# A change to a kernel

A Trainium2 kernel in raw Bass. Each change is traced through the code before it is run; then its result is given, and at the end why.

## The kernel

This version passes the check below. Parts that the changes do not touch are left out, as marked.

~~~python
import math
from contextlib import ExitStack
import numpy as np
import concourse.bass as bass
from concourse import mybir
F32 = mybir.dt.float32
F32R = mybir.dt.float32r
BF16 = mybir.dt.bfloat16
I32 = mybir.dt.int32
U32 = mybir.dt.uint32
ALU = mybir.AluOpType
ACT = mybir.ActivationFunctionType
# ... lines 13 to 15 left out
D = 512
KD = D // P
NT = T // P
BT = 4
NB = NT // BT
BW = BT * P
# ... lines 22 to 28 left out
        self.eng, self.sem, self.n = eng, sem, 0
# ... lines 30 to 34 left out
    def link(self, instruction):
        self.step(instruction)
        self.wait()
# ... lines 38 to 40 left out
    def sem(self, name):
        self.sems.append(self.nc.alloc_semaphore(name=name))
        return self.sems[-1]
# ... lines 44 to 53 left out
class Norm:
    def __init__(self, k, name, scope, n_blocks=NB, stats=None):
# ... lines 56 to 61 left out
        self.half = scope.enter_context(nc.sbuf_tensor(f"{name}_half", [P, n_blocks, BT], F32))
# ... lines 63 to 65 left out
    def vector_stats(self, chain, b, x, tile_loaded=None):
        v = chain.eng
        for t in range(BT):
            if tile_loaded is not None:
                v.wait_ge(tile_loaded[t], 16)
            chain.step(v.bn_stats(self.stats[:, b, t, :], x[:, t, :]))
# ... lines 72 to 79 left out
    def vector_rstd(self, chain, b):
        v = chain.eng
        v.wait_ge(self.std_ready, b + 1)
        chain.link(v.reciprocal(self.r0[:, b, :], self.std[:, b, :]))
        chain.link(v.tensor_tensor(self.half[:, b, :], self.r0[:, b, :], self.r0[:, b, :], ALU.mult))
        chain.link(v.tensor_tensor(self.half[:, b, :], self.half[:, b, :], self.var[:, b, :], ALU.mult))
        chain.link(v.tensor_scalar(self.half[:, b, :], self.half[:, b, :], -0.5, 1.5, ALU.mult, ALU.add))
        chain.link(v.tensor_tensor(self.rstd[:, b, :], self.r0[:, b, :], self.half[:, b, :], ALU.mult))
# ... lines 88 to 90 left out
def make_identity(pool, ident, blank_sem, done_sem):
    pool.memset(ident, 0.0).then_inc(blank_sem, 1)
    pool.wait_ge(blank_sem, 1)
    pool.affine_select(out=ident, in_=ident, compare_op=ALU.not_equal, fill=1.0, base=0,
                       pattern=[[-1, P]], channel_multiplier=1).then_inc(done_sem, 1)
def stage_qkv(k, x, wqkv, ident, values, qk_hi, qk_lo):
    nc = k.nc
    with ExitStack() as s:
        def sb(name, shape, dt=F32):
            return s.enter_context(nc.sbuf_tensor(name, shape, dt))
# ... lines 101 to 133 left out
        part = lambda i: slice(i * D, (i + 1) * D)
        quarter = lambda g: slice(g * P, (g + 1) * P)
        k.clear_past()
        with nc.Block() as block:
# ... lines 138 to 163 left out
            def _(pool):
                make_identity(pool, ident, blank, ident_ready)
            @block.scalar
            def _(act):
                def high_rows(b, c):
# ... lines 169 to 172 left out
                    act.activation(xT_hi[:, b % 2, c, :], p_turn[:, n % 2, :], ACT.Copy).then_inc(xT_hi_ready, 1)
                def high_quarter(g):
                    act.wait_ge(w_first[g], 16)
                    act.activation(w_hi[:, :, quarter(g)], raw(0)[:, :, quarter(g)], ACT.Copy).then_inc(w_first_hi, 1)
                def high_weights(i):
                    act.wait_ge(w_loaded, 16 * i)
                    act.activation(w_hi[:, :, part(i)], raw(i), ACT.Copy).then_inc(w_hi_ready, 1)
# ... lines 180 to 188 left out
                for b in range(NB):
                    if 1 <= b < NB - 1:
                        norm.scalar_root(act, b + 1)
                    for i in range(PER):
# ... lines 193 to 200 left out
                        if i < NQK:
# ... lines 202 to 204 left out
                            act.activation(hi[:, q % NS, :], p_mm[:, n % 4, :], ACT.Copy).then_inc(hi_ready, 1)
                        else:
                            t = b * BT + i - NQK
                            act.activation(values[:, t, :], p_mm[:, n % 4, :], ACT.Copy).then_inc(v_ready, 1)
# ... lines 209 to 254 left out
            def _(pe):
                def turn(b, c):
# ... lines 257 to 261 left out
                    for t in range(BT):
                        m = pe.transpose(p_turn[:, n % 2, t * P:(t + 1) * P], x_in[:, b * BT + t, c * P:(c + 1) * P], ident)
# ... lines 264 to 267 left out
                for b in range(NB):
                    if b >= 1:
                        pe.wait_ge(xT_lo_ready, (b + 1) * KD)
                    for i in range(PER):
# ... lines 272 to 284 left out
                        for p, (c, xs, ws) in enumerate(parts):
# ... lines 286 to 297 left out
def stage_attention(k, ident, values, qk_hi, qk_lo, shift_rows, heads_out, x, resid, wo):
# ... lines 299 to 307 left out
    last_step = [m for m, (j, kt) in enumerate(steps) if kt == (j + 1) * BT - 1]
    NSTEP = len(steps)
    DIAGONAL = [m for m, (j, kt) in enumerate(steps) if kt >= j * BT]
# ... lines 311 to 334 left out
    fill_at = {(kind, m, x if kind == "row" else 0): at for at, (kind, m, x) in enumerate(fill_order)}
    pair_at = {(kind, m, x if kind == "row" else 0): at for at, (kind, m, x) in enumerate(pair_order)}
    STRIDE = -(-(len(pair_order) - 1) // NRING) * NRING
    with ExitStack() as s:
        def sb(name, shape, dt=F32):
            return s.enter_context(nc.sbuf_tensor(name, shape, dt))
# ... lines 341 to 355 left out
        p_out = s.enter_context(nc.psum_tensor("b_p_out", [P, BW], F32))
# ... lines 357 to 399 left out
        def bank(kind, m, x=0, filling=False):
            return (fill_at if filling else pair_at)[kind, m, x] % NRING
        def load_first(eng, stack, offset, j):
            at = slice(j * BW, (j + 1) * BW)
# ... lines 404 to 408 left out
        with nc.Block() as block:
# ... lines 410 to 440 left out
            def _(sp):
                def load_stacks(n, i):
                    for h in range(HPAIR):
                        for part, (q, kk) in enumerate(((qk_hi, qk_hi), (qk_hi, qk_lo), (qk_lo, qk_hi))):
                            dst = slice(part * HD, (part + 1) * HD)
# ... lines 446 to 456 left out
                def pair(n, i, next_loads):
# ... lines 458 to 470 left out
                    else:
                        sp.wait_ge(v_ready, NPAIR)
                        sp.dma_start(values[:, 0:KD, :], wo).then_inc(wo_loaded, 16)
                        for b in range(NB):
                            sp.dma_start(resid[:, place_of(b):place_of(b) + BT, :], rows(x)[:, b * BT:(b + 1) * BT, :]).then_inc(x_loaded, 16)
# ... lines 476 to 485 left out
            def _(act):
# ... lines 487 to 489 left out
                def copy_shift(n, j, ring):
# ... lines 491 to 494 left out
                    act.activation(shift_t[:], p_ring[0:2 * NMAX, ring, 0:P], ACT.Copy).then_inc(shift_copied, 1)
                def copy_out(n, j):
                    act.wait_ge(probs_free, n * NSTEP + last_step[j] + 1 + NPROB)
                    act.activation(out_t[:, j % 2, :], p_out[:], ACT.Copy).then_inc(out_free, 1)
# ... lines 499 to 522 left out
            def _(v):
# ... lines 524 to 545 left out
                def block_out(n, j, ring):
# ... lines 547 to 551 left out
                    v.reciprocal(recip[:], turned_out[:, :, :, HD:HD + 1]).then_inc(recip_ready, 1)
# ... lines 553 to 579 left out
            def _(pe):
# ... lines 581 to 613 left out
                def turn_shift(n, j, ring):
                    pe.wait_ge(shift_ready, n * NB + j + 1)
                    pe.transpose(p_ring[:, ring, 0:P], shift[:].rearrange("p a t -> p (a t)"), ident).then_inc(shift_turned, 1)
# ... lines 617 to 627 left out
                def products(n, i, m):
# ... lines 629 to 638 left out
                    for h in range(HPAIR):
                        mm = pe.matmul(p_out[h * HV:(h + 1) * HV, d:BW], v_pair[i][:, kt, h, :], probs[:, m % NPROB, h, 0:BW - d],
                                       start=(kt == 0), stop=(m in last_step))
                    mm.then_inc(probs_free, 1)
                def turn_out(n, j, ring):
                    pe.wait_ge(out_free, n * NB + j + 1)
                    for t in range(BT):
                        mm = pe.transpose(p_ring[:, ring, t * P:(t + 1) * P], out_t[:, j % 2, t * P:(t + 1) * P], ident)
                    mm.then_inc(out_turned, 1)
                def pair(n, i, next_loads):
                    if is_first(n):
                        for at, (kind, m, x) in enumerate(fill_order):
# ... lines 651 to 692 left out
def stage_attn_out(k, w, ident, heads, resid, row_stats):
    nc = k.nc
    with ExitStack() as s:
        def sb(name, shape, dt=F32):
            return s.enter_context(nc.sbuf_tensor(name, shape, dt))
# ... lines 698 to 707 left out
        with nc.Block() as block:
            @block.scalar
            def _(act):
                def high_heads(t):
# ... lines 712 to 714 left out
                    act.activation(heads_hi[:, t % 2, :, :], p_turn[:, t % 2, :, :], ACT.Copy).then_inc(hi_ready, 1)
                act.activation(w_hi[:], w, ACT.Copy).then_inc(w_hi_ready, 1)
# ... lines 717 to 719 left out
            def _(v):
# ... lines 721 to 723 left out
                def add_rows(t):
                    place = place_of(t // BT) + t % BT
                    v.wait_ge(product, t + 1)
                    v.tensor_tensor(resid[:, place, :], p_mm[:, t % 2, :], resid[:, place, :], ALU.add).then_inc(added, 1)
                    v.wait_ge(added, t + 1)
                    v.bn_stats(row_stats[:, t // BT, t % BT, :], resid[:, place, :]).then_inc(stats_ready, 1)
# ... lines 730 to 737 left out
            def _(pe):
                def turn(t):
                    if t >= 2:
                        pe.wait_ge(lo_ready, t - 1)
                    for c in range(KD):
                        m = pe.transpose(p_turn[:, t % 2, c, :], heads[:, t, c * P:(c + 1) * P], ident)
# ... lines 744 to 783 left out
def place_of(b):
    return ORDER.index(b) * BT
# ... lines 786 to 807 left out
class Dispatch:
    def __init__(self, k, scope, name):
        def sb(what, shape, dt):
            return scope.enter_context(k.nc.sbuf_tensor(f"{name}_{what}", shape, dt))
# ... lines 812 to 820 left out
def stage_router(k, name, ident, resid, row_stats, gate_w, shared_up, shared_down, xn_rows, acc_rows, disp, first, weights):
# ... lines 822 to 825 left out
    with ExitStack() as s:
        def sb(what, shape, dt=F32):
            return s.enter_context(nc.sbuf_tensor(f"{name}_{what}", shape, dt))
# ... lines 829 to 842 left out
        top = sb("top", [P, NT, 8])
# ... lines 844 to 869 left out
        with nc.sbuf_tensor(f"{name}_xT_f1", [P, KD, BW], F32) as xT_f[1]:
# ... lines 871 to 889 left out
        norm = Norm(k, f"{name}_norm", s, stats=row_stats)
        with nc.sbuf_tensor(f"{name}_xT_f0", [P, KD, BW], F32) as xT_f[0]:
            pass
        wdown_hi = sb("wdown_hi", [P, NF, D], F32R)
        with nc.sbuf_tensor(f"{name}_wdown", [P, NF, D], F32) as wdown:
# ... lines 895 to 902 left out
        with ExitStack() as early:
            def sb_early(what, shape, dt=F32):
                return early.enter_context(nc.sbuf_tensor(f"{name}_{what}", shape, dt))
# ... lines 906 to 919 left out
        def sem(what):
            return k.sem(f"{name}_{what}")
# ... lines 922 to 929 left out
        top_ready, exp_ready, weights_ready, weights_stored = sem("top_ready"), sem("exp_ready"), sem("weights_ready"), sem("weights_stored")
# ... lines 931 to 941 left out
        FIRST = [slice(0, PIECE), slice(PIECE, WORDS)]
# ... lines 943 to 953 left out
        UP_HALF = [slice(0, NF * P), slice(NF * P, NG * P)]
        k.clear_past()
        with nc.Block() as block:
            @block.sync
            def _(sp):
# ... lines 959 to 965 left out
                for b in range(NB):
                    sp.wait_ge(normed, (b + 1) * BT)
                    sp.dma_start(xn_out[:, b * BT:(b + 1) * BT, :], xn[:, b % 2 * BT:(b % 2 + 1) * BT, :]).then_inc(xn_stored[b % 2], 16)
                    if b == 1:
                        sp.dma_start(wdown[:, 0:FULL, :], shared_down[0:FULL * P, :].rearrange("(c p) d -> p c d", p=P)).then_inc(down_loaded, 16)
                        for half in (slice(0, TAIL), slice(TAIL, P)):
                            sp.dma_start(wdown[half, FULL, :], shared_down[FULL * P:SM, :]).then_inc(down_loaded, 16)
# ... lines 973 to 1045 left out
            def _(act):
                def copy_block(b):
                    for c in range(KD):
# ... lines 1049 to 1051 left out
                        act.activation(xT_f[b % 2][:, c, :], turn_banks[c], ACT.Copy).then_inc(xTf_ready, 1)
                def copy_logits(b):
# ... lines 1054 to 1056 left out
                    act.activation(logits_t[:, b % 2, :], p_mm[:, 2 + b % 2, :], ACT.Copy).then_inc(logits_t_ready, 1)
                def high_rows(i):
                    for c in range(KD):
                        act.wait_ge(group_done, i * PER + c + 1)
                        act.activation(xT_hi[:, c, :], p_mm[:, (i * PER + c) % 4, :], ACT.Copy).then_inc(xT_hi_ready, 1)
# ... lines 1062 to 1070 left out
                def high_hidden(i, f):
# ... lines 1072 to 1076 left out
                    act.activation(hidden_hi[0:z, f, :], h[0:z, m % 2, :], ACT.Copy).then_inc(hidden_hi_ready, 1)
                def high_shared(i):
                    act.wait_ge(up_loaded[i], 16)
                    act.activation(wup_hi[:, :, UP_HALF[i]], wup[i][:], ACT.Copy).then_inc(up_hi_ready, 1)
# ... lines 1081 to 1091 left out
                for c in range(KD):
                    act.wait_ge(xTf_ready, ORDER[0] * KD + c + 1)
                    act.activation(xT_hi[:, c, :], xT_f[ORDER[0] % 2][:, c, :], ACT.Copy).then_inc(xT_hi_ready, 1)
# ... lines 1095 to 1098 left out
                act.activation(wdown_hi[:], wdown[:], ACT.Copy).then_inc(down_hi_ready, 1)
                act.wait_ge(turned_logits, NB)
                act.wait_ge(up_lo_ready, 2)
                for i in range(NB):
                    if i >= 1:
                        high_rows(i)
                    for f in range(NF):
# ... lines 1106 to 1108 left out
                        if i == NB - 1 and f in (3, 4):
                            act.wait_ge(first_loaded, 16)
                            act.wait_ge(group_done, i * PER + KD)
                            act.activation(first.hi[:, FIRST[f - 3]], first.raw[:, FIRST[f - 3]], ACT.Copy).then_inc(first_hi_ready, 1)
# ... lines 1113 to 1117 left out
                act.activation(first.hi[:, WORDS:WORDS + PIECE], first.raw[:, WORDS:WORDS + PIECE], ACT.Copy).then_inc(first_hi_ready, 1)
                for t in range(2):
                    act.wait_ge(first_turned, t + 1)
                    act.activation(first.rows_hi[:, t, :, :], p_mm[:, t, :].rearrange("p (c w) -> p c w", c=KD), ACT.Copy).then_inc(first_rows_hi_ready, 1)
            @block.vector
            def _(v):
# ... lines 1124 to 1138 left out
                def add_rows(n):
# ... lines 1140 to 1144 left out
                    v.tensor_tensor(acc[:, n % 2, :], down_banks[n % 2], resid[:, n, :], ALU.add).then_inc(acc_ready, 1)
# ... lines 1146 to 1161 left out
                chain.link(v.reciprocal(norm.r0[:], norm.std[:]))
                chain.link(v.tensor_tensor(norm.half[:], norm.r0[:], norm.r0[:], ALU.mult))
                chain.link(v.tensor_tensor(norm.half[:], norm.half[:], norm.var[:], ALU.mult))
                chain.link(v.tensor_scalar(norm.half[:], norm.half[:], -0.5, 1.5, ALU.mult, ALU.add))
                chain.link(v.tensor_tensor(norm.rstd[:], norm.r0[:], norm.half[:], ALU.mult))
                for b in range(NB):
# ... lines 1168 to 1170 left out
                    for t in range(BT):
                        norm.vector_normalize(v, b, t, xn[:, b % 2 * BT + t, :], resid[:, place_of(b) + t, :]).then_inc(normed, 1)
# ... lines 1173 to 1198 left out
                for t in range(NT):
                    v.max(top[:, t, :], masked[:, t, :]).then_inc(top_ready, 1)
                v.wait_ge(top_ready, NT)
                for t in range(NT):
                    chain.step(v.max_index(top_id[:, t, :], top[:, t, :], masked[:, t, :]))
# ... lines 1204 to 1277 left out
                chain.link(v.reciprocal(weight[:], weight[:]))
                chain.link(v.tensor_tensor(weight[:].rearrange("p t e -> p (t e)"), weight[:].rearrange("p t e -> p (t e)"), taken_b[:], ALU.mult))
                chain.link(v.tensor_reduce(weight_sum[:], weight[:], AX.X, ALU.add))
                chain.link(v.reciprocal(weight_sum[:], weight_sum[:]))
                v.tensor_tensor(weight[:], weight[:], weight_sum[:].unsqueeze(2).to_broadcast([P, NT, E]), ALU.mult).then_inc(weights_ready, 1)
                def read_columns(first, outs):
                    v.wait_ge(column_row_ready, first + 1)
                    for n, out in enumerate(outs):
                        v.tensor_copy(out[:], column_row[:, n * 2 * P:n * 2 * P + COLUMNS]).then_inc(column_row_read, 1)
                for i in range(1, NB):
# ... lines 1288 to 1291 left out
                    for f in range(NF):
# ... lines 1293 to 1328 left out
                        if (i, f) == (2, 2):
# ... lines 1330 to 1333 left out
                            chain.link(v.tensor_tensor(diagonal[0:E, 0, :], total[0:E, :], ident[0:E, 0:E], ALU.mult))
                            chain.link(v.memset(ended[0:E, 0, E - 1:E], float(COLUMNS)))
                            chain.link(v.tensor_tensor(diagonal[0:E, 1, :], ended[0:E, 0, :], ident[0:E, 0:E], ALU.mult))
# ... lines 1337 to 1359 left out
            def _(pe):
                def turn_early(b):
                    pe.wait_ge(normed, (b + 1) * BT)
                    for c in range(KD):
                        if b >= 1:
                            pe.wait_ge(xTf_ready, (b - 1) * KD + c + 1)
                        for t in range(BT):
                            m = pe.transpose(turn_banks[c][:, t * P:(t + 1) * P], xn[:, b % 2 * BT + t, c * P:(c + 1) * P], ident)
# ... lines 1368 to 1394 left out
                def turn(i):
# ... lines 1396 to 1398 left out
                    for c in range(KD):
                        q = i * PER + c
                        wait_bank(q)
                        for t in range(BT):
                            m = pe.transpose(p_mm[:, q % 4, t * P:(t + 1) * P], xn[:, slot * BT + t, c * P:(c + 1) * P], ident)
                        m.then_inc(group_done, 1)
                def up(i):
                    pe.wait_ge(xT_lo_ready, (i + 1) * KD)
                    for g in range(NG):
# ... lines 1408 to 1412 left out
                        for n, (c, ws, xs) in enumerate(parts):
# ... lines 1414 to 1418 left out
                        if (i, g) == (2, 6):
                            pe.wait_ge(absent_ready, 1)
                            pe.wait_ge(column_row_read, 5)
                            pe.transpose(count_bank[0:E, 0:P], absent1[:], ident).then_inc(absent_turned, 1)
# ... lines 1423 to 1460 left out
                def turn_first(t):
                    pe.wait_ge(first_gathered[t], 16)
                    for c in range(KD):
                        m = pe.transpose(p_mm[:, t, c * P:(c + 1) * P], first.rows_in[:, t, c * P:(c + 1) * P], ident)
# ... lines 1465 to 1471 left out
                def column_rows(first):
                    pe.wait_ge(columns_ready, 2)
                    for n in range(2 if first < 2 else 1):
                        for half in range(2):
                            m = pe.matmul(column_row[:, (2 * n + half) * P:(2 * n + half + 1) * P], of_column[:, 2 * first + n, half:half + 1], ident, start=True, stop=True)
# ... lines 1477 to 1508 left out
def stage_experts(k, name, ident, weights, xn_rows, acc_rows, disp, first):
    nc = k.nc
    with ExitStack() as s:
        def sb(what, shape, dt=F32):
            return s.enter_context(nc.sbuf_tensor(f"{name}_{what}", shape, dt))
        NY = 3
# ... lines 1515 to 1522 left out
        y = sb("y", [P, NY, D])
# ... lines 1524 to 1528 left out
        def sem(what):
            return k.sem(f"{name}_{what}")
# ... lines 1531 to 1536 left out
        tiles_done, y_ready, y_free, added = sem("tiles_done"), sem("y_ready"), sem("y_free"), sem("added")
# ... lines 1538 to 1540 left out
        SECOND = [slice(WORDS, WORDS + PIECE), slice(WORDS + PIECE, 2 * WORDS)]
# ... lines 1542 to 1551 left out
        with nc.Block() as block:
# ... lines 1553 to 1568 left out
            def _(pool):
# ... lines 1570 to 1574 left out
                def add(t, i, n):
                    pool.wait_ge(ids_out_ready, t + 1)
                    pool.sem_inc(add_order, 1)
                    pool.wait_ge(y_ready, t + 1)
# ... lines 1579 to 1586 left out
                pool.sem_inc(y_free, NY - 1)
# ... lines 1588 to 1592 left out
                with pool.Fori(0, MAX_TURNS) as r:
                    with pool.If(r < n_turns):
                        for q in range(PER_TURN):
                            t = in_turn(r, q)
                            add(t - 1, (1 + q) % NROWS, (1 + q) % NY)
# ... lines 1598 to 1607 left out
            def _(act):
                def copy_rows(t, i):
                    act.wait_ge(turned, t + 1)
                    act.activation(rows_hi[:, i, :, :], p_turn[:], ACT.Copy).then_inc(rows_hi_ready, 1)
# ... lines 1612 to 1617 left out
                def split_next(t, loads, source, place):
# ... lines 1619 to 1625 left out
                    act.activation(hi[:, bass.ds(place, PIECE)], raw[:, bass.ds(source, PIECE)], ACT.Copy).then_inc(split_hi_ready, 1)
                def copy_hidden(t, i):
                    act.wait_ge(hidden_turned, t + 1)
                    act.activation(hidden_hi[:, i, :, :], p_hid[:], ACT.Copy).then_inc(hidden_hi_ready, 1)
                def scale_y(t, i, n, slot):
# ... lines 1631 to 1634 left out
                    act.activation(y[:, n, :], p_y[:, i, :], ACT.Copy, scale=weight).then_inc(y_ready, 1)
# ... lines 1636 to 1639 left out
                act.activation(hi[:, SECOND[1]], raw[:, SECOND[1]], ACT.Copy).then_inc(split_hi_ready, 1)
# ... lines 1641 to 1649 left out
                with act.Fori(0, MAX_TURNS) as r:
                    with act.If(r < n_turns):
                        for q in range(PER_TURN):
# ... lines 1653 to 1656 left out
                            scale_y(t - 1, 1 - i, (1 + q) % NY, (1 + q) % NROWS)
# ... lines 1658 to 1713 left out
            def _(pe):
                def turn_rows(n, i, count):
                    if count is not None:
                        pe.wait_ge(gathered[n], count * 16)
                    for c in range(KD):
                        m = pe.transpose(p_turn[:, c, :], rows_in[:, n, c * P:(c + 1) * P], ident)
                    m.then_inc(turned, 1)
                def up(t, i, at):
                    pe.wait_ge(split_done, 2 if isinstance(t, int) else t + 2)
                    pe.wait_ge(rows_lo_ready, t + 1)
                    for g, p_g in enumerate((p_gate, p_up)):
# ... lines 1725 to 1730 left out
                def turn_hidden(t, i):
                    pe.wait_ge(hidden_ready, t + 1)
                    for c in range(MC):
                        m = pe.transpose(p_hid[:, c, :], hidden[:, i, c * P:(c + 1) * P], ident)
# ... lines 1735 to 1773 left out
def stage_rwkv(k, ident, x_rows, mixes, decay, first, w_kvr, w_out, half_rows, resid, row_stats):
    nc = k.nc
    K_, V_, R_ = range(3)
    PP_, BB_, AA_ = range(3)
    UNITS = NB * KD
    NV, NY = 3, 4
    with ExitStack() as s:
        def sb(what, shape, dt=F32):
            return s.enter_context(nc.sbuf_tensor(f"r_{what}", shape, dt))
# ... lines 1783 to 1795 left out
        vv = sb("v", [P, NV, BW])
        er = sb("er", [P, NV, BW])
        delta = sb("delta", [P, 2, BW])
        kt = sb("kt", [P, 2, 2, BW])
        e = sb("e", [P, NV, 2, BW])
        ev = sb("ev", [P, 2, BW])
        top = sb("top", [P, 2, BW])
        below = sb("below", [P, BW])
        y = sb("y", [P, NY, BW])
        state = sb("state", [P, 3, KD, BW + 1])
        x_add = sb("x_add", [P, BT, D])
        norm = Norm(k, "r_norm", s)
        p_turn = s.enter_context(nc.psum_tensor("r_p_turn", [P, BW], F32))
        p_mm = s.enter_context(nc.psum_tensor("r_p_mm", [P, 3, BW], F32))
        p_out = s.enter_context(nc.psum_tensor("r_p_out", [P, BT, D], F32))
        def sem(what):
            return k.sem(f"r_{what}")
        x_first = [sem(f"x_first{t}") for t in range(BT)]
        x_loaded = [sem(f"x_loaded{i}") for i in range(2)]
        w_loaded = [sem(f"w_loaded{j}") for j in range(3)]
        vec_loaded, wo_loaded = sem("vec_loaded"), sem("wo_loaded")
        steps, act_steps, pool_steps = sem("vector_steps"), sem("scalar_steps"), sem("pool_steps")
        w_exp, vec_ready = sem("w_exp"), sem("vec_ready")
        normed, turned, xT_ready = sem("normed"), sem("turned"), sem("xT_ready")
# ... lines 1820 to 1826 stand in the diff
        STORED = NB // 2
        assert sorted(ORDER[:STORED]) == list(range(STORED, NB))
        def shifted_of(b, j):
            return y if (b, j) == (1, V_) else shifted
        k.clear_past()
        with nc.Block() as block:
            @block.sync
            def _(sp):
                for t in range(BT):
                    sp.dma_start(xn[:, 0, t, :], x_tiles[:, t, :]).then_inc(x_first[t], 16)
                sp.dma_start(mix[:], mixes).then_inc(vec_loaded, 16)
                sp.dma_start(w[:], decay).then_inc(vec_loaded, 16)
                sp.dma_start(u[:], first).then_inc(vec_loaded, 16)
                for j in range(3):
                    sp.dma_start(wkvr[:, j, :, :], w_kvr[:, j, :, :]).then_inc(w_loaded[j], 16)
                sp.dma_start(xn[:, 1, :, :], x_tiles[:, BT:2 * BT, :]).then_inc(x_loaded[1], 16)
                sp.dma_start(wo[:], w_out).then_inc(wo_loaded, 16)
                for t in range(BT):
                    sp.dma_start(x_add[:, t, :], x_tiles[:, t, :]).then_inc(x_add_loaded[t], 16)
                for b in range(2, NB):
                    sp.wait_ge(turned, (b - 1) * BT)
                    sp.dma_start(xn[:, b % 2, :, :], x_tiles[:, b * BT:(b + 1) * BT, :]).then_inc(x_loaded[b % 2], 16)
                for b in range(NB - 1):
                    for t in range(BT):
                        sp.wait_ge(out_added, b * BT + t + 1)
                        if b < STORED:
                            sp.dma_start(half_tiles[:, b * BT + t, :], x_add[:, t, :]).then_inc(out_stored[t], 16)
                    for t in range(BT):
                        if b < STORED:
                            sp.wait_ge(out_stored[t], 16 * (b + 1))
                        sp.dma_start(x_add[:, t, :], x_tiles[:, (b + 1) * BT + t, :]).then_inc(x_add_loaded[t], 16)
                    if b == STORED - 1:
                        sp.wait_ge(product, (NB - 1) * KD * 3)
                        sp.wait_ge(mixed_ready, 3 * NB)
                        for half in range(STORED):
                            sp.dma_start(resid[:, place_of(half):place_of(half) + BT, :], half_tiles[:, half * BT:(half + 1) * BT, :]).then_inc(resid_loaded, 16)
                sp.wait_ge(resid_loaded, 16 * STORED)
            @block.gpsimd
            def _(pool):
                chain = Chain(pool, pool_steps)
                def fraction_top(n):
                    c = n % KD
                    pool.wait_ge(e_ready, n + 1)
                    chain.step(pool.tensor_tensor(vv[:, n % NV, :], e[:, n % NV, 1, :], vv[:, n % NV, :], ALU.mult))
                    pool.wait_ge(scans_done, 2 * (n + 1))
                    if n >= 2:
                        pool.wait_ge(y_ready, n - 1)
                    chain.step(pool.tensor_tensor(top[:, n % 2, :], e[:, n % NV, 0, :], state[:, AA_, c, 0:BW], ALU.mult))
                    chain.wait()
                    pool.tensor_tensor(top[:, n % 2, :], top[:, n % 2, :], vv[:, n % NV, :], ALU.add).then_inc(top_ready, 1)
                for n in range(UNITS):
                    if n >= 2:
                        pool.wait_ge(division_begun, n - 1)
                    pool.wait_ge(kt_ready, n + 1)
                    pool.wait_ge(copied, 3 * n + V_ + 1)
                    if n >= 2:
                        pool.wait_ge(scans_done, 2 * (n - 1))
                    chain.link(pool.tensor_tensor(ev[:, n % 2, :], kt[:, n % 2, 1, :], vv[:, n % NV, :], ALU.mult))
                    pool.sem_inc(ev_ready, 1)
# ... lines 1886 to 1892 stand in the diff
                chain = Chain(act, act_steps)
                def copy_rows(b, t):
                    if t == 0 and b >= 1:
                        act.wait_ge(scaled, 3 * KD + (b - 1) * 6 * KD)
                        act.wait_ge(mixed_ready, 3)
                        chain.link(act.activation(xT[:, :, 0:1], xT[:, :, BW:BW + 1], ACT.Copy))
                    act.wait_ge(turned, b * BT + t + 1)
                    src = p_out[:, t, :] if b == 0 else p_turn[:]
                    act.activation(xT[:, :, 1 + t * P:1 + (t + 1) * P], src.rearrange("p (c t) -> p c t", c=KD), ACT.Copy).then_inc(xT_ready, 1)
                def scale_rows(b, j):
                    act.wait_ge(xT_ready, (b + 1) * BT)
                    if b >= 2:
                        act.wait_ge(product, (b - 1) * KD * 3)
                    for c in range(KD):
                        act.activation(mixed[:, b % 2, j, c, :], xT[:, c, 1:BW + 1], ACT.Copy, scale=mix[:, j, c:c + 1]).then_inc(scaled, 1)
                def scale_shifted(b, j):
                    into = shifted_of(b, j)
                    if (b, j) == (1, R_):
                        act.wait_ge(mixed_ready, 4)
                    elif b >= 2:
                        act.wait_ge(mixed_ready, b * 3 + j)
                    for c in range(KD):
                        act.activation(into[:, c, :], xT[:, c, 0:BW], ACT.Copy, scale=mix1[:, j, c:c + 1]).then_inc(scaled, 1)
                def copy_product(n, j):
                    act.wait_ge(product, 3 * n + j + 1)
                    if j == K_:
                        if n >= 2:
                            act.wait_ge(delta_ready, n - 1)
                        act.activation(kk[:, n % 2, :], p_mm[:, j, :], ACT.Copy).then_inc(copied, 1)
                    elif j == V_:
                        if n >= NV:
                            act.wait_ge(top_ready, n - NV + 1)
                        act.activation(vv[:, n % NV, :], p_mm[:, j, :], ACT.Copy).then_inc(copied, 1)
                    else:
                        if n >= NV:
                            act.wait_ge(y_ready, n - NV + 1)
                        act.activation(er[:, n % NV, :], p_mm[:, j, :], ACT.Exp, scale=-1.0).then_inc(copied, 1)
                def keep_take(n):
                    c = n % KD
                    act.wait_ge(delta_ready, n + 1)
                    if n >= 2:
                        act.wait_ge(scans_done, 2 * (n - 1))
# ... lines 1935 to 1937 left out
                def past_now(n):
                    c = n % KD
                    if n >= NV:
                        act.wait_ge(y_ready, n - NV + 1)
                    chain.step(act.activation(e[:, n % NV, 0, :], delta[:, n % 2, :], ACT.Relu, bias=u[:, c:c + 1]))
                    chain.link(act.activation(e[:, n % NV, 1, :], delta[:, n % 2, :], ACT.Relu, bias=u_neg[:, c:c + 1], scale=-1.0))
                    act.activation(e[:, n % NV, :, :], e[:, n % NV, :, :], ACT.Exp, scale=-1.0).then_inc(e_ready, 1)
# ... lines 1945 to 1953 left out
                for n in range(UNITS):
# ... lines 1955 to 1957 left out
                    if n == 2:
                        scale_shifted(1, K_)
                    elif ahead and c >= 2:
                        scale_rows(b + 1, c - 1)
                    elif ahead and n >= 1:
                        copy_rows(b + 1, 2 * c)
                    keep_take(n)
                    if n == 0:
                        copy_rows(1, 0)
                    copy_product(n, V_)
                    if ahead and c < 2:
                        copy_rows(b + 1, 2 * c + 1)
                    if n == 2:
                        scale_rows(1, V_)
                    if ahead and c == 1 and b >= 1:
                        scale_rows(b + 1, K_)
                    if ahead and c >= 1 and n != 1:
                        scale_shifted(b + 1, c - 1)
                    past_now(n)
                    copy_product(n, R_)
                    if n == 1:
# ... lines 1979 to 1984 stand in the diff
                def normalize(b):
                    norm.vector_rstd(chain, b)
                    for t in range(BT):
                        norm.vector_normalize(v, b, t, xn[:, b % 2, t, :], xn[:, b % 2, t, :]).then_inc(normed, 1)
                def stats(b):
                    v.wait_ge(x_loaded[b % 2], 16 * (b // 2 + b % 2))
                    norm.vector_stats(chain, b, xn[:, b % 2, :, :])
                def finish_mix(b, j):
                    if b == 0:
                        for c in range(KD):
                            v.wait_ge(scaled, j * KD + c + 1)
                            chain.step(v.scalar_tensor_tensor(mixed[:, 0, j, c, :], xT[:, c, 0:BW], mix1[:, j, c:c + 1], mixed[:, 0, j, c, :], ALU.mult, ALU.add))
                        chain.wait()
                        v.sem_inc(mixed_ready, 1)
                    else:
                        v.wait_ge(scaled, 3 * KD + ((b - 1) * 3 + j + 1) * 2 * KD)
                        v.tensor_tensor(mixed[:, b % 2, j, :, :], mixed[:, b % 2, j, :, :], shifted_of(b, j)[:], ALU.add).then_inc(mixed_ready, 1)
                def advance_peak(n):
                    c = n % KD
                    v.wait_ge(copied, 3 * n + K_ + 1)
                    chain.link(v.tensor_tensor_scan(state[:, PP_, c, 1:BW + 1], w[:, c:c + 1].to_broadcast([P, BW]), kk[:, n % 2, :], state[:, PP_, c, 0:1], ALU.add, ALU.max))
                    if n >= 2:
                        v.wait_ge(e_ready, n - 1)
                    v.tensor_tensor(delta[:, n % 2, :], kk[:, n % 2, :], state[:, PP_, c, 0:BW], ALU.subtract).then_inc(delta_ready, 1)
                def sums(n):
                    c = n % KD
                    v.wait_ge(kt_ready, n + 1)
                    v.tensor_tensor_scan(state[:, BB_, c, 1:BW + 1], kt[:, n % 2, 0, :], kt[:, n % 2, 1, :], state[:, BB_, c, 0:1], ALU.mult, ALU.add).then_inc(scans_done, 1)
                    v.wait_ge(ev_ready, n + 1)
                    v.tensor_tensor_scan(state[:, AA_, c, 1:BW + 1], kt[:, n % 2, 0, :], ev[:, n % 2, :], state[:, AA_, c, 0:1], ALU.mult, ALU.add).then_inc(scans_done, 1)
                def divide(n):
                    c = n % KD
                    v.wait_ge(scans_done, 2 * n + 1)
                    v.wait_ge(e_ready, n + 1)
                    chain.link(v.tensor_tensor(below[:], e[:, n % NV, 0, :], state[:, BB_, c, 0:BW], ALU.mult))
                    chain.link(v.tensor_tensor(below[:], below[:], e[:, n % NV, 1, :], ALU.add))
                    v.wait_ge(copied, 3 * n + R_ + 1)
# ... lines 2022 to 2027 stand in the diff
                    v.wait_ge(top_ready, n + 1)
                    if n >= NY:
                        v.wait_ge(y_used, n - NY + 1)
                    v.tensor_tensor(y[:, n % NY, :], top[:, n % 2, :], below[:], ALU.mult).then_inc(y_ready, 1)
                    v.wait_ge(y_ready, n + 1)
                    if n + KD < UNITS:
                        v.wait_ge(scans_done, 2 * n + 2)
                        v.wait_ge(delta_ready, n + 1)
                        chain.link(v.tensor_copy(state[:, :, c, 0:1], state[:, :, c, BW:BW + 1]))
                def add_out(b):
                    for t in range(BT):
                        if t < BT - 1:
# ... lines 2040 to 2051 stand in the diff
                    for t in range(BT):
                        v.bn_stats(row_stats[:, b, t, :], resid[:, place_of(b) + t, :]).then_inc(row_stats_ready, 1)
                chain.step(v.memset(xT[:, :, 0:1], 0.0))
                chain.step(v.memset(state[:, PP_, :, 0:1], NEG))
                chain.link(v.memset(state[:, BB_:AA_ + 1, :, 0:1], 0.0))
                for t in range(BT):
                    v.wait_ge(x_first[t], 16)
                    chain.step(v.bn_stats(norm.stats[:, 0, t, :], xn[:, 0, t, :]))
                chain.wait()
                for t in range(BT):
                    chain.step(v.bn_aggr(norm.mean_var[:, 0, t, :], norm.stats[:, 0, t, :]))
                chain.wait()
                v.tensor_scalar(norm.var[:, 0, :], norm.mean_var[:, 0, :, 1], EPS, None, ALU.add).then_inc(norm.var_ready, 1)
                normalize(0)
                v.wait_ge(w_exp, 1)
                v.wait_ge(vec_loaded, 48)
                v.tensor_scalar(mix1[:], mix[:], -1.0, 1.0, ALU.mult, ALU.add).then_inc(vec_ready, 1)
                v.tensor_scalar(w[:], w_neg[:], -1.0, None, ALU.mult).then_inc(vec_ready, 1)
                v.tensor_scalar(u_neg[:], u[:], -1.0, None, ALU.mult).then_inc(vec_ready, 1)
                v.wait_ge(vec_ready, 3)
                v.wait_ge(xT_ready, BT)
                finish_mix(0, K_)
# ... lines 2074 to 2080 stand in the diff
                    if n < UNITS:
                        advance_peak(n)
                    if n == 0:
                        normalize(1)
                    if n == 3:
                        finish_mix(1, V_)
                        v.wait_ge(mixed_ready, 3 + V_ + 1)
                    if n >= 3:
                        quotients(n - 3)
                    if c == 3 and 1 <= b < NB:
                        add_out(b - 1)
                    if n < UNITS and b + 2 < NB and c == 1:
# ... lines 2093 to 2107 stand in the diff
                def turn(b, t):
                    pe.wait_ge(normed, b * BT + t + 1)
                    if b * BT + t > BT:
                        pe.wait_ge(xT_ready, b * BT + t)
                    dst = p_out[:, t, :] if b == 0 else p_turn[:]
                    for c in range(KD):
                        m = pe.transpose(dst[:, c * P:(c + 1) * P], xn[:, b % 2, t, c * P:(c + 1) * P], ident)
                    m.then_inc(turned, 1)
                def project(n, j):
                    b, c = n // KD, n % KD
                    if b == 0 and c == 0:
                        pe.wait_ge(w_loaded[j], 16)
                    if c == 0:
                        pe.wait_ge(mixed_ready, b * 3 + j + 1)
                    if n >= 1:
                        pe.wait_ge(copied, 3 * (n - 1) + j + 1)
                    for kc in range(KD):
                        m = pe.matmul(p_mm[:, j, :], wkvr[:, j, kc, c * P:(c + 1) * P], mixed[:, b % 2, j, kc, :], start=(kc == 0), stop=(kc == KD - 1))
                    m.then_inc(product, 1)
                def output(n):
                    b, c = n // KD, n % KD
# ... lines 2129 to 2136 stand in the diff
                        if t == BT - 1:
                            m.then_inc(y_used, 1)
                        elif c == KD - 1:
                            m.then_inc(out_ready, 1)
                for t in range(BT):
                    turn(0, t)
                for n in range(UNITS):
                    b, c = n // KD, n % KD
                    project(n, K_)
                    if b + 1 < NB and c < 2 and n >= 1:
                        turn(b + 1, 2 * c)
                    project(n, V_)
                    if b + 1 < NB and c < 2 and n >= 1:
                        turn(b + 1, 2 * c + 1)
                    project(n, R_)
                    if n == 0:
                        turn(1, 0)
# ... lines 2154 to 2161 stand in the diff
    a = {n: np.asarray(inputs["L0_ffn_" + n]) for n in ("gate_w", "w_gate", "w_up", "w_down", "sw_gate", "sw_up", "sw_down")}
    pair = np.stack([a["w_gate"], a["w_up"]], 2)
    pair = pair.reshape(E, KD, P, 2 * M).transpose(0, 2, 1, 3)
    down = np.pad(a["w_down"], ((0, 0), (0, MC * P - M), (0, 0)))
    down = down.reshape(E, MC, P, D).transpose(0, 2, 1, 3).reshape(E, P, MC * D)
    whole = np.stack([a["sw_gate"][:, :FULL * P].reshape(D, FULL, P), a["sw_up"][:, :FULL * P].reshape(D, FULL, P)], 2)
    shared = np.concatenate([whole.reshape(D, 2 * FULL * P), a["sw_gate"][:, FULL * P:], a["sw_up"][:, FULL * P:]], 1)
    return {
        "gate_w": on_partitions(a["gate_w"]),
        "sup": on_partitions(shared),
        "sdown": np.ascontiguousarray(a["sw_down"]),
        "experts": np.ascontiguousarray(np.concatenate([pair.reshape(E, P, UP), down], 2)),
    }
def lay_rwkv(inputs):
    a = {n: np.asarray(inputs["L0_attn_b_" + n]) for n in
         ("time_decay", "time_first", "time_mix_k", "time_mix_v", "time_mix_r", "key_w", "value_w", "receptance_w", "output_w")}
    column = lambda v: v.reshape(KD, P).T
    return {
        "mixes": np.ascontiguousarray(np.stack([column(a["time_mix_" + n]) for n in "kvr"], 1)),
        "decay": np.ascontiguousarray(column(a["time_decay"])),
        "first": np.ascontiguousarray(column(a["time_first"])),
# ... lines 2183 to 2187 left out
def build(nc, x, w_project, w_attn_out, gate_w, shared_up, shared_down, expert_weights,
          mixes, decay, first, w_kvr, w_rwkv_out, out):
    x2, out2 = x.rearrange("b t d -> (b t) d"), out.rearrange("b t d -> (b t) d")
    with ExitStack() as ctx:
# ... lines 2192 to 2194 left out
        ident = ctx.enter_context(nc.sbuf_tensor("ident", [P, P], F32))[:]
        row_stats = ctx.enter_context(nc.sbuf_tensor("row_stats", [P, NB, BT, 6], F32))[:]
        def resid_at():
            return -(-nc.sbuf_base // 32) * 32
        def layer(n, fill, acc_rows):
            xn_rows = k.dram(f"xn_rows{n}", [ROWS, D + E])
            with ExitStack() as s:
                disp = Dispatch(k, s, f"disp{n}")
                first = FirstExpert(k, s, f"first{n}")
                with ExitStack() as r:
                    k.resid_at = resid_at()
                    resid = r.enter_context(nc.sbuf_tensor(f"resid{n}", [P, NT, D], F32))
                    if n == 2:
                        assert k.resid_at == filled_at
                        resid = filled
                    fill(resid)
                    stage_router(k, f"f{n}", ident, resid, row_stats, gate_w, shared_up, shared_down, xn_rows, acc_rows, disp, first, expert_weights)
                    k.end_stage()
                stage_experts(k, f"g{n}", ident, expert_weights, xn_rows, acc_rows, disp, first)
                k.end_stage()
        def attention(resid):
            with ExitStack() as s:
                values = s.enter_context(nc.sbuf_tensor("values", [P, NT, D], F32))
                stage_qkv(k, x2, w_project, ident, values, qk_hi, qk_lo)
                k.end_stage()
                heads = s.enter_context(nc.sbuf_tensor("heads", [P, NT, D], F32))
                stage_attention(k, ident, values, qk_hi, qk_lo, shift_rows, heads, x2, resid, w_attn_out)
                k.end_stage()
                stage_attn_out(k, values[:, 0:KD, :], ident, heads, resid, row_stats)
# ... lines 2224 to 2228 left out
        stage_rwkv(k, ident, mixed_rows, mixes, decay, first, w_kvr, w_rwkv_out, k.dram("half_rows", [T // 2, D]), filled, row_stats)
        k.end_stage()
        layer(2, lambda resid: None, out2)
# ... lines 2232 to 2256 left out
~~~

## The check

Each version is built for the chip and then run in the instruction-level simulator with its race detector on. The run must end, and the outputs must be finite and agree with the reference within bounds. A version can fail by a data race, a semaphore race, a deadlock, NaN or inf, wrong values, a read of memory that it has not written, or a refusal by the build. The simulator fills memory that was never written with NaN and refuses most reads of bytes that still belong to an earlier tile.

## Change 1, to the kernel above

~~~diff
--- before.py
+++ after.py
@@ -1820,7 +1820,8 @@
         scaled, mixed_ready, product, copied = sem("scaled"), sem("mixed_ready"), sem("product"), sem("copied")
         delta_ready, kt_ready, e_ready, ev_ready = sem("delta_ready"), sem("kt_ready"), sem("e_ready"), sem("ev_ready")
         scans_done, top_ready, y_ready, y_used, out_ready, out_added = sem("scans_done"), sem("top_ready"), sem("y_ready"), sem("y_used"), sem("out_ready"), sem("out_added")
-        division_begun = sem("division_begun")
+        division_begun, last_half = sem("division_begun"), sem("last_half")
+        HALVES = [slice(0, BW // 2), slice(BW // 2, BW)]
         x_add_loaded = [sem(f"x_add_loaded{t}") for t in range(BT)]
         out_stored, resid_loaded, row_stats_ready = [sem(f"out_stored{t}") for t in range(BT)], sem("resid_loaded"), sem("row_stats_ready")
         x_tiles, half_tiles = rows(x_rows), rows(half_rows)
@@ -1886,7 +1887,7 @@
                     if n >= 2:
                         fraction_top(n - 2)
                 for n in range(UNITS - 2, UNITS):
-                    pool.wait_ge(division_begun, n + 1)
+                    pool.wait_ge(division_begun, n)
                     fraction_top(n)
             @block.scalar
             def _(act):
@@ -1979,6 +1980,12 @@
                         scale_rows(1, K_)
                     if b + 2 < NB and c == 2:
                         norm.scalar_root(act, b + 2)
+                for t in range(BT):
+                    if t < BT - 1:
+                        act.wait_ge(out_ready, (NB - 1) * (BT - 1) + t + 1)
+                    else:
+                        act.wait_ge(y_used, NB * KD)
+                    act.activation(resid[:, place_of(NB - 1) + t, :], p_out[:, t, :], ACT.Copy).then_inc(out_added, 1)
             @block.vector
             def _(v):
                 chain = Chain(v, steps)
@@ -2022,6 +2029,19 @@
                     chain.link(v.scalar_tensor_tensor(below[:], er[:, n % NV, :], 1.0, below[:], ALU.add, ALU.mult))
                     v.sem_inc(division_begun, 1)
                     chain.step(v.reciprocal(below[:], below[:]))
+                def divide_last(n):
+                    c = n % KD
+                    v.wait_ge(scans_done, 2 * n + 1)
+                    v.wait_ge(e_ready, n + 1)
+                    chain.link(v.tensor_tensor(below[:], e[:, n % NV, 0, :], state[:, BB_, c, 0:BW], ALU.mult))
+                    chain.link(v.tensor_tensor(below[:], below[:], e[:, n % NV, 1, :], ALU.add))
+                    v.wait_ge(copied, 3 * n + R_ + 1)
+                    chain.link(v.scalar_tensor_tensor(below[:], er[:, n % NV, :], 1.0, below[:], ALU.add, ALU.mult))
+                    v.wait_ge(top_ready, n + 1)
+                    v.wait_ge(y_used, n - NY + 1)
+                    for h, half in enumerate(HALVES):
+                        chain.link(v.reciprocal(below[:, half], below[:, half]))
+                        v.tensor_tensor(y[:, n % NY, half], top[:, n % 2, half], below[:, half], ALU.mult).then_inc(last_half if h == 0 else y_ready, 1)
                 def quotients(n):
                     c = n % KD
                     chain.wait()
@@ -2040,12 +2060,12 @@
                             v.wait_ge(out_ready, b * (BT - 1) + t + 1)
                         else:
                             v.wait_ge(y_used, (b + 1) * KD)
-                        v.wait_ge(x_add_loaded[t], 16 * (b + 1))
-                        into = x_add[:, t, :] if b < STORED else resid[:, place_of(b) + t, :]
-                        v.tensor_tensor(into, p_out[:, t, :], x_add[:, t, :], ALU.add).then_inc(out_added, 1)
                         if b == NB - 1:
-                            v.wait_ge(out_added, b * BT + t + 1)
-                            v.bn_stats(row_stats[:, b, t, :], resid[:, place_of(b) + t, :]).then_inc(row_stats_ready, 1)
+                            v.bn_stats(row_stats[:, b, t, :], p_out[:, t, :]).then_inc(row_stats_ready, 1)
+                        else:
+                            v.wait_ge(x_add_loaded[t], 16 * (b + 1))
+                            into = x_add[:, t, :] if b < STORED else resid[:, place_of(b) + t, :]
+                            v.tensor_tensor(into, p_out[:, t, :], x_add[:, t, :], ALU.add).then_inc(out_added, 1)
                 def row_statistics(b):
                     if b < STORED:
                         v.wait_ge(resid_loaded, 16 * STORED)
@@ -2074,7 +2094,7 @@
                 stats(1)
                 finish_mix(0, V_)
                 finish_mix(0, R_)
-                for n in range(UNITS + 3):
+                for n in range(UNITS + 2):
                     b, c = n // KD, n % KD
                     if 1 <= n <= UNITS:
                         sums(n - 1)
@@ -2093,15 +2113,18 @@
                         stats(b + 2)
                     if n < UNITS and b + 2 < NB and c == 3:
                         normalize(b + 2)
-                    if 2 <= n < UNITS + 2:
+                    if 2 <= n <= UNITS:
                         divide(n - 2)
-                    if UNITS - 2 <= n <= UNITS:
+                    if UNITS - 2 <= n < UNITS:
                         row_statistics(n - (UNITS - 2))
+                    if n == UNITS - 1:
+                        row_statistics(2)
                     if n < UNITS:
                         if n == 2:
                             finish_mix(1, K_)
                         elif b + 1 < NB and c >= 1 and n != 1:
                             finish_mix(b + 1, c - 1)
+                divide_last(UNITS - 1)
                 add_out(NB - 1)
             @block.tensor
             def _(pe):
@@ -2129,8 +2152,11 @@
                     if n == 0:
                         pe.wait_ge(wo_loaded, 16)
                         pe.wait_ge(xT_ready, BT)
-                    pe.wait_ge(y_ready, n + 1)
+                    if n < UNITS - 1:
+                        pe.wait_ge(y_ready, n + 1)
                     for t in range(BT):
+                        if n == UNITS - 1 and t % (BT // 2) == 0:
+                            pe.wait_ge(*((last_half, 1) if t == 0 else (y_ready, n + 1)))
                         if c == 0 and b >= 1:
                             pe.wait_ge(out_added, (b - 1) * BT + t + 1)
                         m = pe.matmul(p_out[:, t, :], y[:, n % NY, t * P:(t + 1) * P], wo[:, c, :], start=(c == 0), stop=(c == KD - 1))
@@ -2154,8 +2180,12 @@
                         turn(1, 1)
                     if n >= 3:
                         output(n - 3)
-                for n in range(UNITS - 3, UNITS):
-                    output(n)
+                output(UNITS - 3)
+                for t in range(BT):
+                    pe.wait_ge(x_add_loaded[t], 16 * NB)
+                    pe.matmul(p_out[:, t, :], ident, x_add[:, t, :], start=False, stop=False)
+                output(UNITS - 2)
+                output(UNITS - 1)
 def on_partitions(w):
     return np.ascontiguousarray(w.reshape(-1, P, w.shape[-1]).transpose(1, 0, 2))
 def lay_ffn(inputs):
~~~

### Trace

1. Hunks in order.
- H1: new semaphore `last_half`, and `HALVES` = columns 0:256 and 256:512 (BW = 512).
- H2: the Pool tail waits `division_begun >= n` instead of n+1.
- H3: ScalarE copies `p_out[:, t, :]` into `resid`, incrementing `out_added`; it waits on `out_ready` and `y_used`.
- H4: `divide_last`, touching `below`, `y`, `top`, `last_half`, `y_ready`; it does not increment `division_begun`.
- H5: `add_out(NB-1)` becomes `bn_stats` read directly from `p_out`, with no wait on `out_added`.
- H6, H7: the vector loop is one trip shorter; `divide` runs to n = UNITS; `row_statistics(2)` moves to n = UNITS-1; `divide_last` is called.
- H8: the last `output` waits on `last_half` and `y_ready` per half.
- H9: identity matmuls add `x_add` into `p_out`.

2. Constants. KD = 512/128 = 4 and BT = 4. T is not printed. The old calls `row_statistics(n - (UNITS - 2))` gave blocks 0, 1, 2, and `add_out` gave block NB-1, which makes NB = 4, UNITS = 16, STORED = 2. `p_out` is [P, 4, 512] fp32: 2 KiB per t, so one whole bank per t across all 128 partitions.

3. H2, H4, `division_begun`. `divide(n - 2)` runs for n = 2..16, units 0..14, so the count ends at 15. The Pool tail waits 14 (n = 14) and 15 (n = 15); the main loop waits at most n-1 = 14. All are reachable. Did the old wait guard data? `fraction_top(n)` writes `vv` and `top[:, n % 2]` under its own waits: `e_ready >= n+1`, `scans_done >= 2*(n+1)`, `y_ready >= n-1`. For n = 15 the previous reader of `top[:, 1]` is `quotients(13)`, whose multiply brings `y_ready` to 14, exactly the value waited for. For n = 14, `top[:, 0]` needs `y_ready >= 13`, from `quotients(12)`. Those lines close it.

4. Is there a cycle between Pool and VectorE at the tail? Vector trips: n = 15 runs `sums(14)`, `advance_peak(15)`, `quotients(12)`, `add_out(2)`, `divide(13)`. n = 16 runs `sums(15)`, `quotients(13)`, `divide(14)`. n = 17 runs `quotients(14)`, which needs `top_ready >= 15`. `fraction_top(14)` needs division 14 (n = 15), scans 30 (n = 15) and `y_ready` 13 (n = 15), so it is met. `fraction_top(15)` needs division 15, scans 32 and `y_ready` 14, all from trip 16. `divide_last` then gets `top_ready >= 16`. No cycle forms.

5. H4, `below` and `y`. `quotients(14)` reads `below`, then `v.wait_ge(y_ready, n + 1)` holds VectorE until that read has completed, before `divide_last` overwrites it. Inside the halves loop, `chain.link(reciprocal(below[:, half]))` is waited on before the multiply reads that half. The second reciprocal writes 256:512 while the first multiply reads 0:256: disjoint bytes. The slot is `y[:, 15 % 4 = 3]`, last read by `output(11)`; `y_used >= 15 - 4 + 1 = 12` covers it. `y_ready` ends at 15 + 1 = 16.

6. H8. For n = 15, t = 0 waits `last_half >= 1` and t = 0, 1 read `y` columns 0:256. t = 2 waits `y_ready >= 16` and t = 2, 3 read 256:512. Each read matches the half its semaphore announces. `last_half` has a single increment.

7. H9, values. `output(UNITS - 3)` is n = 13, c = 1. `output(12)`, issued in the loop at n = 15, has `start=(c == 0)` on each bank. The Trainium skill, PSUM — Partial Sum Buffer, states that a matmul write sets the written-bits of its columns and that a later matmul without the first flag accumulates there. So `ident.T @ x_add[:, t, :]` adds onto the partial sum. Shapes are [128,128] by [128,512], both fp32, with the output in one bank. `x_add_loaded[t]` gets 16 at the start and 16 for each b = 0, 1, 2, totalling 64 = 16*NB; the last load is `x_tiles[(2+1)*BT + t]`, block 3. That load waits `out_added >= 9..12` from `add_out(2)`, which needs `output(11)`. The sum equals the old `p_out + x_add`.

8. H6, H7, `row_statistics(2)` at n = 15. It comes after `add_out(2)` in the same trip. Its wait for b >= STORED lies among lines not printed in the diff, so this step gives no finding.

9. H3, counts. `out_ready` gets 3 increments per block. ScalarE waits 3*3 + t + 1 = 10, 11, 12 for t = 0, 1, 2, and `y_used >= 16` for t = 3. These are the increments on the c = 3 matmuls of `output(15)`. `out_added` receives 12 from VectorE before ScalarE's four, since `output(12)` waits for 9..12, so no wait on it is ambiguous. The writes into `resid` at block 3's place follow product 48 and every mix.

10. H3 against H5: who touches bank t of `p_out` after the last matmul?
- ScalarE: `act.wait_ge(out_ready, (NB - 1) * (BT - 1) + t + 1)`, then `act.activation(resid[...], p_out[:, t, :], ACT.Copy)`.
- VectorE: `v.wait_ge(out_ready, b * (BT - 1) + t + 1)` with b = 3, then `v.bn_stats(row_stats[:, b, t, :], p_out[:, t, :])`.
For t = 0 both wait for 10, for t = 1 both for 11, for t = 2 both for 12, for t = 3 both for `y_used >= 16`.

11. Does anything order the two reads? The old line `v.wait_ge(out_added, b * BT + t + 1)` was removed from the b == NB-1 branch, and the old statistics read `resid` in SBUF. ScalarE does not wait on `row_stats_ready` in its new loop. VectorE has finished `divide_last` and sits at the `out_ready` wait; ScalarE has finished unit 15's `past_now` and `copy_product`, which `divide_last` needed, and sits at the same value. One matmul increment releases both. The Trainium skill, PSUM — Partial Sum Buffer, states that two different engines on one bank and quadrant at once raise a collision, a ScalarE read against a VectorE read included, with wrong data for the readers. Both reads cover all four quadrants of the same bank. This is an unordered PSUM bank conflict, first on `p_out[:, 0, :]`.

12. Remaining operands. `bn_stats` has one PSUM tensor input of 512 fp32, legal for VectorE. The ScalarE copy reads PSUM and writes SBUF. TensorE writing bank t+1 while bank t is read uses a different bank. No SBUF or PSUM is added; one semaphore is.

13. Weighing. Semaphore counts close (steps 3, 4, 9), the halves are ordered (steps 5, 6), and the identity accumulation gives the right sum (step 7). The one fault shown by printed lines is the pair of reads of the same `p_out` bank by ScalarE and VectorE, released by one increment and unordered on every schedule. It comes at the end of `stage_rwkv`, with nothing failing earlier. A pass would need the detector to ignore read-against-read in a bank. The forecast is a PSUM bank conflict, reported as a data race.

Verdict before the run: it fails with a data race (chance of passing: 17 in 100).

### Result

The version failed with a data race.

~~~text
PsumBankConflict: PSUM bank conflict (core 0): Activation READ(r_p_out) and the earlier DVE READ(r_p_out) both use PSUM bank 4, partitions 0-31, and nothing orders them: the earlier instruction is DVE instruction #2675 and engine Activation is only synchronized with DVE instructions through #2672.
Prior Instruction I-13749 : DVE BNStats wait:S[r_out_ready]>=10 out=[dt.float32@row_stats_set+72:[[96, 128], [1, 6]]] in=[dt.float32@r_p_out_set:[[2048, 128], [1, 512]]]  update:S[r_row_stats_ready]++1
Current Instruction I-13075 : ACT Activation wait:S[r_out_ready]>=10 out=[dt.float32@time_mixed_12306_set+2048:[[8192, 128], [1, 512]]] in=[dt.float32@r_p_out_set:[[2048, 128], [1, 512]], 0, 1, 0] func=ActivationFunctionType.Copy  update:S[r_out_added]++1
~~~

## Trying a fix

Steps 10 and 11 found it. DVE #2675, the `bn_stats` for `t = 0`, and I-13075, the ScalarE Copy, both wait for `r_out_ready` >= 10 and read bank 4; Activation is ordered only through DVE #2672. A per-tile order is missing; waiting on `out_added` supplies it for all four tiles.

~~~diff
--- before.py
+++ after.py
@@ -2062,4 +2062,5 @@
                             v.wait_ge(y_used, (b + 1) * KD)
                         if b == NB - 1:
+                            v.wait_ge(out_added, b * BT + t + 1)
                             v.bn_stats(row_stats[:, b, t, :], p_out[:, t, :]).then_inc(row_stats_ready, 1)
                         else:
~~~

VectorE gives 12 `out_added` increments, and `output(12)` waits for them before ScalarE can add its four. Values 13 to 16 therefore mean that the copies of tiles 0 to 3 are done, and each `bn_stats` follows the copy of its bank. ScalarE waits for nothing from `add_out(NB - 1)`, so no cycle arises, and no space is added. The remaining risk is a fault hidden behind this one, such as the identity sums or the moved statistics. Chance of passing: 88 in 100.

The patched version passed the check.

The patched version passes in the simulator (it was not run on a chip). The patch cures the fault: both reads of each `p_out` bank remain, and `bn_stats` for tile t now starts only after ScalarE's copy of it. That gives up their overlap on one bank; the copy of the next tile may still run beside the statistics. A ScalarE wait on `row_stats_ready` for 13 to 16 would order the pair the other way. The moved statistics and identity sums passed only as part of the whole.

## Why change 1 failed

The rule comes from the Trainium skill, PSUM — Partial Sum Buffer: two engines on one bank and quadrant at once collide, read against read included, and the readers mostly get wrong data. A chip would likely be harmed where the two reads overlap (not run on a chip). Before the change, VectorE alone read these banks after block 3's output matmuls, and its statistics read `resid` in SBUF.

The trace in hindsight. Steps 10 and 11 decided it. Step 8 is false in placing a wait for b >= STORED on lines not printed: the diff and the kernel together print `row_statistics` in full, and it waits only for b < STORED. The failure does not depend on it.

Step 2 inferred NB = 4 with T left out; the wait value 10 agrees with it. For `row_statistics(2)`, `divide(13)` with its `chain.link` waits stands between it and `add_out(2)` in the same trip. Step 7 took the order of `out_added` and `x_add` from counts. The patched version keeps those lines and passes, which settles them for the simulator only. The doubt in step 13, whether the detector ignores read against read in a bank, is settled: it reports it.

To carry over. When a change lets two engines access the same PSUM bank and quadrant, check that a chain of waits orders the two accesses, even when both are reads. Waiting on the same producer increment does not order them.
